# Selective scan, top-two mixture of experts, and attention over eight sequences

A Trainium2 kernel in Tile, and a series of changes to it. Each change is traced through the code, then its result is given.

`scan_moe_layer` walks 16 steps, two halves of 512 positions for each of eight batches, and runs the state scan on VectorE in 16 quads per step. Between scan pieces, `slot(t)` issues one unit of the 64-entry table `SLOTS`: projections for the coming step, and output projection, normalization, gating and experts for the finished one, sharing three `mm` PSUM banks. Units yield reads with a delay in slots, and `slot` issues the reads that are due before it starts its own unit. `attention_layer` then computes row maxima 24 steps ahead of the scores, while the generators `prep` and `normalize` are advanced in pieces for the neighbouring batches. Code order on TensorE, ScalarE, VectorE and GpSimd is kept by `tc.manual_schedule`, and semaphores are generated from the reads and writes recorded in that order.

## The inputs

The reference program's inputs, by name, type and shape:

~~~text
L0_attn_hidden_states: float32 [8, 1024, 256]
L0_attn_w_in: float32 [1024, 256]
L0_attn_w_conv: float32 [512, 1, 4]
L0_attn_w_xproj: float32 [96, 512]
L0_attn_w_dt: float32 [512, 64]
L0_attn_b_dt: float32 [512]
L0_attn_A_log: float32 [512, 16]
L0_attn_D: float32 [512]
L0_attn_w_out: float32 [256, 512]
L0_ffn_W_qkv: float32 [256, 768]
L0_ffn_b_qkv: float32 [768]
L0_ffn_W_gate: float32 [256, 8]
L0_ffn_b_gate: float32 [8]
L0_ffn_W_experts: float32 [8, 256, 256]
L0_ffn_b_experts: float32 [8, 256]
~~~

## The kernel

This version passes the check below.

~~~python
from contextlib import ExitStack
import concourse.bass as bass
import concourse.tile as tile
from concourse import mybir
from concourse._compat import with_exitstack
from concourse.masks import make_identity
F32 = mybir.dt.float32
F32R = mybir.dt.float32r
AF = mybir.ActivationFunctionType
ALU = mybir.AluOpType
AX = mybir.AxisListType
PSUM = bass.MemoryType.PSUM
DRAM = bass.MemoryType.DRAM
P = 128
H = 256
DIN = 512
NS = 16
R = 64
KC = 4
CH = DIN // P
HK = H // P
LT = 512
NH = 16
HD = 16
NE = 8
EPS = 1e-5
def step(gen):
    if gen is not None:
        next(gen, None)
def drain(gen):
    if gen is not None:
        for _ in gen:
            pass
SLOTS = """
- pt0 pt1 e13 e14 ph0 ph1 po0
po1 po2 po3 ph2 ph3 pc0 pc1 e15
- - - yt0 yt1 pc2 pc3 pg
- px0 px1 - - pr0 pr1 -
- - - - e0 pd0 pd1 gt
- e1 bi0 e2 bi1 pd2 pd3 e3
- e4 e5 e6 - pr2 pr3 e7
- e8 e9 e10 - e11 e12 -
""".split()
@with_exitstack
def scan_moe_layer(
    ctx, tc, ident, x, w_in, w_conv, w_x, w_dt, b_dt, a_log, d_skip, w_out, sel, rep,
    w_gate, b_gate, w_exp, b_exp, acc, x2T,
):
    nc = tc.nc
    NB, L, _ = x.shape
    NSTEP = L // LT
    TT = LT // P
    NM, NR, ND = 4, 4, 32
    ORDER = (0, 2, 1, 3)
    wp = ctx.enter_context(tc.tile_pool(name="s_w", bufs=1))
    p1 = ctx.enter_context(tc.tile_pool(name="s_1", bufs=1))
    p2 = ctx.enter_context(tc.tile_pool(name="s_2", bufs=2))
    p5 = ctx.enter_context(tc.tile_pool(name="s_5", bufs=5))
    p6 = ctx.enter_context(tc.tile_pool(name="s_6", bufs=6))
    ps_y = ctx.enter_context(tc.tile_pool(name="s_psy", bufs=1, space=PSUM))
    ps_a = ctx.enter_context(tc.tile_pool(name="s_psa", bufs=3, space=PSUM))
    ps_b = ctx.enter_context(tc.tile_pool(name="s_psb", bufs=1, space=PSUM))
    ps_m = ctx.enter_context(tc.tile_pool(name="s_psm", bufs=3, space=PSUM))
    dp = ctx.enter_context(tc.tile_pool(name="s_dram", bufs=2, space=DRAM))
    steps = [(b, s) for b in range(NB) for s in range(NSTEP)]
    NSTEPS, QUADS = len(steps), CH * 4
    K = NSTEPS * QUADS
    work = [{} for _ in steps]
    quads = {}
    def load_x(i, tag):
        b, s = steps[i]
        pool = p1 if tag == "xp" else p2
        t = work[i][tag] = pool.tile([P, TT, H], F32, tag=tag, name=f"{tag}_{b}_{s}")
        nc.sync.dma_start(t, x[b, s * LT : (s + 1) * LT, :].rearrange("(t p) h -> p t h", p=P))
    load_x(0, "xp")
    wi = wp.tile([P, HK, 2 * DIN], F32, name="wi")
    nc.sync.dma_start(wi, w_in.rearrange("(k p) d -> p k d", p=P))
    wc = wp.tile([P, CH, NR], F32, name="wc")
    nc.sync.dma_start(wc, w_conv)
    sl = wp.tile([P, ND], F32, name="sl")
    nc.sync.dma_start(sl, sel)
    wx = wp.tile([P, CH, R + 48], F32, name="wx")
    nc.vector.memset(wx, 0.0)
    wxr = w_x.rearrange("(c p) r -> p c r", p=P)
    nc.sync.dma_start(wx[:, :, 0 : R + NS], wxr[:, :, 0 : R + NS])
    nc.sync.dma_start(wx[:, :, R + 32 : R + 48], wxr[:, :, R + NS : R + 2 * NS])
    wd = wp.tile([R, DIN], F32, name="wd")
    nc.sync.dma_start(wd, w_dt)
    bd = wp.tile([P, CH], F32, name="bd")
    nc.sync.dma_start(bd, b_dt)
    dd = wp.tile([P, CH], F32, name="dd")
    nc.sync.dma_start(dd, d_skip)
    am = wp.tile([P, CH, 4, NR], F32, name="am")
    nc.sync.dma_start(am.rearrange("p c g r -> p (c g r)"), a_log)
    wo = wp.tile([P, CH, H], F32, name="wo")
    nc.sync.dma_start(wo, w_out.rearrange("(c p) h -> p c h", p=P))
    rp = wp.tile([R + NS, 2, P], F32, name="rp")
    nc.sync.dma_start(rp[R : R + NS].rearrange("n g p -> n (g p)"), rep)
    cw = wp.tile([P, CH, NR, ND], F32, name="cw")
    for c in range(CH):
        for r in range(NR):
            nc.vector.tensor_scalar_mul(cw[:, c, r, :], sl, wc[:, c, r : r + 1])
    amf = am.rearrange("p c g r -> p (c g r)")
    nc.scalar.activation(amf, amf, AF.Exp)
    nc.vector.tensor_scalar_mul(amf, amf, -1.0)
    dg = wp.tile([P, CH, P], F32, name="dg")
    for c in range(CH):
        nc.vector.tensor_scalar_mul(dg[:, c, :], ident, dd[:, c : c + 1])
    half = wp.tile([P, TT], F32, name="half")
    nc.gpsimd.memset(half, -0.5)
    zero = wp.tile([P, KC - 1], F32, name="zero")
    nc.gpsimd.memset(zero, 0.0)
    wg = wp.tile([P, HK, NE], F32, name="wg")
    nc.sync.dma_start(wg, w_gate.rearrange("(k p) e -> p k e", p=P))
    bg = wp.tile([1, NE], F32, name="bg")
    nc.sync.dma_start(bg, b_gate.unsqueeze(0))
    one = wp.tile([1, P], F32, name="one")
    nc.gpsimd.memset(one, 1.0)
    be = wp.tile([NE, H], F32, name="be")
    nc.sync.dma_start(be, b_exp)
    we = wp.tile([P, HK, NE, H], F32, name="we")
    lower = wp.tile([P, NE, NE], F32, name="lower")
    nc.gpsimd.memset(lower, 1.0)
    nc.gpsimd.affine_select(
        out=lower, in_=lower, compare_op=ALU.is_gt, fill=0.0, base=0,
        pattern=[[1, NE], [-1, NE]], channel_multiplier=0,
    )
    state = wp.tile([P, CH, 4, NR], F32, name="state")
    def bank(name):
        return ps_m.tile([P, LT], F32, tag="mm", name=name)
    def transposed(name, xt, k):
        pt = bank(name)
        for t in range(TT):
            nc.tensor.transpose(pt[:, t * P : (t + 1) * P], xt[:, t, k * P : (k + 1) * P], ident)
        return pt
    def unit_pt(i, k):
        o = work[i]
        pt = transposed(f"pt_{i}_{k}", o["xp"], k)
        if k == 0:
            o["xT"] = p1.tile([P, HK, LT], F32, tag="xT", name=f"xT_{i}")
        yield 2, lambda: nc.scalar.copy(o["xT"][:, k, :], pt)
    def project(name, i, col):
        pr = bank(name)
        for k in range(HK):
            nc.tensor.matmul(pr, wi[:, k, col : col + P], work[i]["xT"][:, k, :], start=(k == 0), stop=(k == HK - 1))
        return pr
    def load_taps(i, c):
        b, s = steps[i]
        t = work[i]["hx", c] = p2.tile([P, NR, LT], F32, tag="hx", name=f"hx_{i}_{c}")
        src = work[i]["hd"][c].rearrange("(r d) t -> d r t", d=ND)
        for k in range(KC):
            nc.sync.dma_start(t[ND * k : ND * k + ND], src[:, :, s * LT + k : s * LT + k + LT])
    def unit_ph(i, c):
        b, s = steps[i]
        o = work[i]
        ph = project(f"ph_{i}_{c}", i, c * P)
        if c == 0:
            o["hd"] = work[i - 1]["hd"] if s else dp.tile([CH, P, KC - 1 + L], F32, tag="hd", name=f"hd_{b}")
        def read():
            hs = p2.tile([P, LT], F32, tag="hs", name=f"hs_{i}_{c}")
            nc.scalar.copy(hs, ph)
            if s == 0:
                nc.sync.dma_start(o["hd"][c, :, 0 : KC - 1], zero)
            nc.sync.dma_start(o["hd"][c, :, KC - 1 + s * LT : KC - 1 + (s + 1) * LT], hs)
            if c < 2:
                load_taps(i, c)
        yield 2, read
    def unit_pc(i, c):
        o = work[i]
        pc = o["pc", c] = bank(f"pc_{i}_{c}")
        hx = o.pop(("hx", c))
        for r in range(NR):
            nc.tensor.matmul(pc[ND * r : ND * r + ND, :], cw[:, c, r, :], hx[:, r, :], start=True, stop=True)
        if c < 2:
            load_taps(i, c + 2)
        def read():
            for d in (c - 1, c):
                o["u", d] = p6.tile([P, LT], F32, tag="u", name=f"u_{i}_{d}")
                nc.scalar.activation(o["u", d], o.pop(("pc", d)), AF.Silu)
        if c % 2:
            yield 2, read
    def unit_px(i, j):
        o = work[i]
        if j == 0:
            o["px"] = bank(f"px_{i}")
        px = o["px"]
        for c in (2 * j, 2 * j + 1):
            nc.tensor.matmul(px[: R + 48, :], wx[:, c, :], o["u", c], start=(c == 0), stop=(c == CH - 1))
        def read():
            xd = o["xd"] = p2.tile([R + 48, LT], F32, tag="xd", name=f"xd_{i}")
            nc.scalar.copy(xd, px[: R + 48, :])
            bc = o["bc"] = dp.tile([2, NS, LT], F32, tag="bc", name=f"bc_{i}")
            for a in range(2):
                nc.sync.dma_start(bc[a], xd[R + 32 * a : R + 32 * a + NS, :])
        if j:
            yield 2, read
    def unit_pd(i, c):
        o = work[i]
        pd = o["pd", c] = bank(f"pd_{i}_{c}")
        nc.tensor.matmul(pd, wd[:, c * P : (c + 1) * P], o["xd"][0:R, :], start=True, stop=True)
        def read():
            for d in (c - 1, c):
                du = p2.tile([P, 2, LT], F32, tag="du", name=f"du_{i}_{d}")
                nc.scalar.activation(du[:, 0, :], o.pop(("pd", d)), AF.Softplus, bias=bd[:, d : d + 1])
                nc.gpsimd.tensor_mul(du[:, 1, :], du[:, 0, :], o["u", d])
                dl = o["dl", d] = dp.tile([P, 2, LT], F32, tag=f"dl{d}", name=f"dl_{i}_{d}")
                nc.sync.dma_start(dl, du)
        if c % 2:
            yield 2, read
    def unit_pr(i, c):
        o = work[i]
        o["pr", c] = project(f"pr_{i}_{c}", i, DIN + c * P)
        if c == 0:
            o["g"] = p2.tile([P, CH, LT], F32, tag="g", name=f"g_{i}")
        def read():
            for d in (c - 1, c):
                nc.scalar.activation(o["g"][:, d, :], o.pop(("pr", d)), AF.Silu)
        if c % 2:
            yield 2, read
    def unit_po(i, t):
        o = work[i]
        xt = o["xf"]
        if t == 0:
            for key, shape in (("mv", [P, TT, 2]), ("rs", [P, TT]), ("nm", [P, TT])):
                o[key] = p1.tile(shape, F32, tag=f"ln_{key}", name=f"{key}_s{i}")
        mv, rs, nm = o["mv"], o["rs"], o["nm"]
        po = bank(f"po_{i}_{t}")
        for c in range(CH):
            nc.tensor.matmul(
                po[:, 0:H], o["g"][:, c, t * P : (t + 1) * P], wo[:, c, :], start=(c == 0), stop=(c == CH - 1)
            )
        def read():
            nc.vector.tensor_add(xt[:, t, :], po[:, 0:H], xt[:, t, :])
            st = p2.tile([P, 6], F32, tag="ln_st", name=f"st_s{i}_{t}")
            nc.vector.bn_stats(st, xt[:, t, :])
            nc.vector.bn_aggr(mv[:, t, :], st)
        def scale():
            nc.gpsimd.tensor_scalar_add(rs, mv[:, :, 1], EPS)
            nc.gpsimd.tensor_tensor(rs, rs, half, ALU.pow)
            nc.gpsimd.tensor_mul(nm, mv[:, :, 0], rs)
            nc.gpsimd.tensor_scalar_mul(nm, nm, -1.0)
        def apply():
            for j in (t - 1, t):
                nc.scalar.activation(xt[:, j, :], xt[:, j, :], AF.Identity, bias=nm[:, j : j + 1], scale=rs[:, j : j + 1])
        yield 2, read
        if t == TT - 1:
            yield 2, scale
        if t % 2:
            yield 9 - t // 2, apply
    def unit_yt(i, k):
        b, s = steps[i]
        o = work[i]
        pt = transposed(f"yt_{i}_{k}", o["xf"], k)
        if k == 0:
            o["yT"] = p1.tile([P, HK, LT], F32, tag="yT", name=f"yT_{i}")
        def read():
            nc.scalar.copy(o["yT"][:, k, :], pt)
            if k == HK - 1:
                nc.sync.dma_start(x2T[b][:, :, s * LT : (s + 1) * LT], o["yT"])
        yield 2, read
    def unit_pg(i, _):
        o = work[i]
        pg = bank(f"pg_{i}")[:, 0 : TT * NE].rearrange("p (t e) -> p t e", e=NE)
        for t in range(TT):
            for k in range(HK):
                nc.tensor.matmul(
                    pg[:, t, :], o["yT"][:, k, t * P : (t + 1) * P], wg[:, k, :], start=(k == 0), stop=False
                )
            nc.tensor.matmul(pg[:, t, :], one, bg, start=False, stop=True)
        full = [P, TT, NE, NE]
        lg = p1.tile([P, TT, NE], F32, tag="lg", name=f"lg_{i}")
        mx = p1.tile([P, TT], F32, tag="gmx", name=f"gmx_{i}")
        ex = p1.tile([P, TT, NE], F32, tag="gex", name=f"gex_{i}")
        sm = p1.tile([P, TT, 1], F32, tag="gsm", name=f"gsm_{i}")
        pairs = p1.tile([P, 2] + full[1:], F32, tag="gp", name=f"gp_{i}")
        gt, eq = pairs[:, 0], pairs[:, 1]
        rk = p1.tile([P, TT, NE], F32, tag="grk", name=f"grk_{i}")
        cb = o["cb"] = p1.tile([P, TT, NE], F32, tag="gcb", name=f"gcb_{i}")
        def logits():
            nc.scalar.copy(lg, pg)
            nc.vector.tensor_reduce(mx, pg, AX.X, ALU.max, negate=True)
        def compare():
            for t in range(TT):
                nc.scalar.activation(ex[:, t, :], pg[:, t, :], AF.Exp, bias=mx[:, t : t + 1], accum_out=sm[:, t, :])
            other = lg.unsqueeze(2).to_broadcast(full)
            own = pg.unsqueeze(3).to_broadcast(full)
            nc.vector.tensor_tensor(gt, other, own, ALU.is_gt)
            nc.vector.tensor_tensor(eq, other, own, ALU.is_equal)
        def ties():
            nc.vector.reciprocal(sm, sm)
            nc.gpsimd.tensor_mul(eq, eq, lower.unsqueeze(1).to_broadcast(full))
            nc.gpsimd.tensor_add(gt, gt, eq)
        def rank():
            nc.vector.tensor_reduce(rk, gt, AX.X, ALU.add)
        def chosen():
            nc.gpsimd.tensor_scalar(rk, rk, 1.5, None, ALU.is_lt)
            nc.gpsimd.tensor_mul(ex, ex, sm.to_broadcast([P, TT, NE]))
            nc.gpsimd.tensor_mul(cb, rk, ex)
        yield 2, logits
        yield 3, compare
        yield 4, ties
        yield 8, rank
        yield 9, chosen
    def unit_gt(i, _):
        o = work[i]
        pc = bank(f"pgt_{i}")
        for t in range(TT):
            nc.tensor.matmul(pc[:NE, t * P : (t + 1) * P], o["cb"][:, t, :], ident, start=True, stop=True)
        def read():
            o["cT"] = p1.tile([NE, LT], F32, tag="gp", name=f"gcT_{i}")
            nc.scalar.copy(o["cT"], pc[:NE, :])
        yield 2, read
    def unit_bi(i, t2):
        o = work[i]
        pe = bank(f"pbi_{i}_{t2}").rearrange("p (e f) -> p e f", e=2)
        for j in range(2):
            t = 2 * t2 + j
            nc.tensor.matmul(pe[:, j, :], o["cT"][:, t * P : (t + 1) * P], be, start=True, stop=True)
        xt = o["xf"][:, 2 * t2 : 2 * t2 + 2, :]
        yield 2, lambda: nc.vector.tensor_add(xt, pe, xt)
    def unit_e(i, n):
        b, s = steps[i]
        o = work[i]
        t, e2 = divmod(n, NE // 2)
        xt = o["xf"]
        pe = bank(f"pe_{i}_{n}")
        for k in range(HK):
            nc.tensor.matmul(
                pe, o["yT"][:, k, t * P : (t + 1) * P],
                we[:, k, 2 * e2 : 2 * e2 + 2, :].rearrange("p e f -> p (e f)"),
                start=(k == 0), stop=(k == HK - 1),
            )
        def read():
            for j in range(2):
                e = 2 * e2 + j
                nc.vector.scalar_tensor_tensor(
                    xt[:, t, :], pe[:, j * H : (j + 1) * H], o["cb"][:, t, e : e + 1], xt[:, t, :], ALU.mult, ALU.add
                )
            if n == 2 * NE - 1:
                nc.sync.dma_start(acc[b][s * LT : (s + 1) * LT, :].rearrange("(t p) h -> p t h", p=P), xt)
        yield 2, read
    ahead = {"pt": unit_pt, "ph": unit_ph, "pc": unit_pc, "px": unit_px, "pd": unit_pd, "pr": unit_pr}
    behind = {"po": unit_po, "yt": unit_yt, "pg": unit_pg, "gt": unit_gt, "bi": unit_bi, "e": unit_e}
    due = {}
    def slot(t):
        i, j = divmod(t, len(SLOTS))
        if j == 8 and 0 <= i + 2 < NSTEPS:
            load_x(i + 2, "xp")
        if j == 2 and 0 < i <= NSTEPS:
            load_x(i - 1, "xf")
        for read in due.pop(t, ()):
            read()
        name = SLOTS[j].rstrip("0123456789")
        n = int(SLOTS[j][len(name) :] or 0)
        reads = ()
        if name in ahead and i + 1 < NSTEPS:
            reads = ahead[name](i + 1, n)
        elif name in behind:
            m = i - 2 if name == "e" and j < 16 else i - 1
            if 0 <= m < NSTEPS:
                reads = behind[name](m, n)
        for later, read in reads:
            due.setdefault(t + later, []).append(read)
    def place(k):
        i, cj = divmod(k, QUADS)
        c, j = divmod(cj, 4)
        return i, c, ORDER[j], work[i]
    def copy_b(k):
        i, c, g, o = place(k)
        pb = quads["b", k] = ps_b.tile([P, LT], F32, tag="pb", name=f"pb_{k}")
        nc.tensor.matmul(pb, rp[R : R + NS, g, :], o["xd"][R : R + NS, :], start=True, stop=True)
    def load_bc(i, g):
        o = work[i]
        for a, tag in ((0, "bt"), (1, "ct")):
            if a == 1 or g > 1:
                t = o[tag, g] = p1.tile([P, LT], F32, tag=f"{tag}{g}", name=f"{tag}_{i}_{g}")
                for m in range(NM):
                    row = o["bc"][a, 4 * m + g : 4 * m + g + 1]
                    nc.sync.dma_start(t[ND * m : ND * m + ND], row.to_broadcast([ND, LT]))
    def load_chunk(i, c):
        t = work[i]["ex", c] = p2.tile([P, NR, 2, LT], F32, tag="ex", name=f"ex_{i}_{c}")
        src = work[i].pop(("dl", c)).rearrange("(r d) a t -> d r (a t)", d=ND)
        for m in range(NM):
            nc.sync.dma_start(t[ND * m : ND * m + ND].rearrange("d r a t -> d r (a t)"), src)
    def exp(n):
        k, r = divmod(n, NR)
        if k >= K:
            return
        i, c, g, o = place(k)
        da = quads[k, r] = ps_a.tile([P, LT], F32, tag="da", name=f"da_{n}")
        nc.scalar.activation(da, o["ex", c][:, r, 0, :], AF.Exp, scale=am[:, c, g, r : r + 1])
    def times_b(k):
        if k >= K:
            return
        i, c, g, o = place(k)
        t = quads[k] = p5.tile([P, NR, LT], F32, tag="dz", name=f"dz_{k}")
        full = [P, NR, LT]
        if g < 2:
            nc.vector.tensor_mul(t, o["ex", c][:, :, 1, :], quads.pop(("b", k)).unsqueeze(1).to_broadcast(full))
        else:
            nc.gpsimd.tensor_mul(t, o["ex", c][:, :, 1, :], o["bt", g].unsqueeze(1).to_broadcast(full))
    def times_c(k):
        i, c, g, o = place(k)
        t = quads[k]
        nc.gpsimd.tensor_mul(t, t, o["ct", g].unsqueeze(1).to_broadcast([P, NR, LT]))
    def sum_states(k):
        i, c, g, o = place(k)
        if g == ORDER[0]:
            y = o["y"] = ps_y.tile([P, LT], F32, tag="y", name=f"y_{i}_{c}")
            nc.tensor.matmul(y, dg[:, c, :], o.pop(("u", c)), start=True, stop=True)
        y, t = o["y"], quads.pop(k)
        for r in range(NR):
            nc.tensor.matmul(
                y[ND * r : ND * r + ND, :], sl, t[:, r, :], start=False, stop=True, skip_group_check=True
            )
    def gate(k):
        i, c, g, o = place(k)
        if g == ORDER[-1]:
            nc.vector.tensor_mul(o["g"][:, c, :], o["y"], o["g"][:, c, :])
    eng = mybir.EngineType
    with tc.manual_schedule(engines={eng.PE, eng.Activation, eng.DVE, eng.Pool}):
        for t in range(-len(SLOTS), 0):
            slot(t)
        load_chunk(0, 0)
        for g in ORDER:
            load_bc(0, g)
        load_chunk(0, 1)
        for k in range(HK):
            nc.sync.dma_start(we[:, k], w_exp[:, k * P : (k + 1) * P, :].rearrange("e p f -> p e f"))
        copy_b(0)
        times_b(0)
        copy_b(2)
        times_b(1)
        exp(0)
        exp(1)
        for k in range(K + 2):
            i, cj = divmod(k, QUADS)
            if cj > 12 and i + 1 < NSTEPS:
                load_bc(i + 1, ORDER[cj - 13])
            if cj == 0 and 0 < i < NSTEPS:
                load_bc(i, ORDER[3])
            for r in range(NR):
                if k < K:
                    _, c, g, _ = place(k)
                    da, t = quads.pop((k, r)), quads[k]
                    nc.vector.tensor_tensor_scan(
                        t[:, r, :], da, t[:, r, :],
                        0.0 if steps[i][1] == 0 else state[:, c, g, r : r + 1], ALU.mult, ALU.add,
                    )
                    exp(NR * k + r + 2)
                if r == 0 and 0 <= k - 2 < K:
                    sum_states(k - 2)
                if r == 1:
                    times_b(k + 2)
                    if cj % 4 == 3 and k // 4 + 2 < CH * NSTEPS:
                        load_chunk(*divmod(k // 4 + 2, CH))
                if r == 2 and 0 <= k - 2 < K:
                    gate(k - 2)
                if r == 3:
                    if k % 2 == 0 and k + 4 < K:
                        copy_b(k + 4)
                    if k < K:
                        if steps[i][1] + 1 < NSTEP:
                            nc.scalar.copy(state[:, c, g, :], quads[k][:, :, LT - 1])
                        times_c(k)
                slot(NR * k + r)
        for t in range(NR * (K + 2), len(SLOTS) * (NSTEPS + 1) + 18):
            slot(t)
@with_exitstack
def attention_layer(ctx, tc, ident, acc_in, x2T, w_qkv, b_qk, b_v, out):
    nc = tc.nc
    NB = len(acc_in)
    S = acc_in[0].shape[0]
    NT = S // P
    QB = 512
    NQ = S // QB
    TQ = QB // P
    NP = NH // 2
    HC = P // HD
    KS = 4 * HD
    RING = 3
    LEAD = 24
    TILES = 2 * NT
    PIECES = 24
    VW = HD + 1
    wp = ctx.enter_context(tc.tile_pool(name="a_w", bufs=1))
    p1 = ctx.enter_context(tc.tile_pool(name="a_1", bufs=1))
    p2 = ctx.enter_context(tc.tile_pool(name="a_2", bufs=2))
    p3 = ctx.enter_context(tc.tile_pool(name="a_3", bufs=3))
    p5 = ctx.enter_context(tc.tile_pool(name="a_5", bufs=5))
    ps_s = ctx.enter_context(tc.tile_pool(name="a_pss", bufs=3, space=PSUM))
    ps_a = ctx.enter_context(tc.tile_pool(name="a_psa", bufs=1, space=PSUM))
    ps_m = ctx.enter_context(tc.tile_pool(name="a_psm", bufs=1, space=PSUM))
    dp = ctx.enter_context(tc.tile_pool(name="a_dram", bufs=2, space=DRAM))
    wr = wp.tile([P, HK, 3 * H], F32, name="wr")
    nc.sync.dma_start(wr, w_qkv.rearrange("(k p) f -> p k f", p=P))
    bqk = wp.tile([P, 2, H // P], F32, name="bqk")
    nc.sync.dma_start(bqk, b_qk)
    bv = wp.tile([P, H], F32, name="bv")
    nc.sync.dma_start(bv, b_v.partition_broadcast(P))
    half = wp.tile([P, NT], F32, name="ahalf")
    nc.gpsimd.memset(half, -0.5)
    vaug = []
    for i in range(2):
        t = wp.tile([P, NT, NH * VW + 32 - VW], F32, name=f"vaug{i}")
        nc.gpsimd.memset(t, 1.0)
        vaug.append(t)
    qmx, kmx, qst, kst = [], [], [], []
    for i in range(RING):
        qmx.append(wp.tile([P, S], F32R, name=f"qmx{i}"))
        kmx.append(wp.tile([P, S], F32R, name=f"kmx{i}"))
        qst.append(wp.tile([KS + 2, 2, S], F32R, name=f"qst{i}"))
        t = wp.tile([KS + 2, 2, S], F32R, name=f"kst{i}")
        nc.gpsimd.memset(t[KS : KS + 2].bitcast(F32), 1.0)
        kst.append(t)
    def prep(b, o):
        acc = p2.tile([P, NT, H], F32, tag="acc", name=f"acc_{b}")
        nc.sync.dma_start(acc, acc_in[b].rearrange("(t p) h -> p t h", p=P))
        o["acc"] = acc
        xT = p2.tile([P, HK, S], F32, tag="xT", name=f"axT_{b}")
        nc.sync.dma_start(xT, x2T[b])
        yield
        yield
        o["d"] = []
        for c in range(H // P):
            d = dp.tile([2, P, 2, 2, S], F32, tag=f"qk{c}", name=f"qk_{b}_{c}")
            o["d"].append(d)
            for a in range(2):
                for q in range(NQ):
                    pq = ps_m.tile([P, QB], F32, tag="mm", name=f"pq_{b}_{c}_{a}_{q}")
                    for k in range(HK):
                        nc.tensor.matmul(
                            pq, wr[:, k, a * H + c * P : a * H + (c + 1) * P], xT[:, k, q * QB : (q + 1) * QB],
                            start=(k == 0), stop=(k == HK - 1),
                        )
                    hl = p3.tile([P, 2, QB], F32R, tag="hl", name=f"hl_{b}_{c}_{a}_{q}")
                    nc.scalar.activation(hl[:, 0, :], pq, AF.Identity, bias=bqk[:, a, c : c + 1])
                    nc.vector.scalar_tensor_tensor(
                        hl[:, 1, :], pq, bqk[:, a, c : c + 1], hl[:, 0, :].bitcast(F32), ALU.add, ALU.subtract
                    )
                    for i in range(2):
                        dst = d[a, :, :, i, :] if a == 0 else d[a, :, i, :, :]
                        nc.sync.dma_start(dst[:, :, q * QB : (q + 1) * QB], hl.bitcast(F32))
                    yield
        va = vaug[b % 2]
        o["v"] = va
        for t2 in range(NT // 2):
            pv = ps_m.tile([P, 2, H], F32, tag="mm", name=f"pv_{b}_{t2}")
            for j in range(2):
                t = 2 * t2 + j
                for k in range(HK):
                    nc.tensor.matmul(
                        pv[:, j, :], xT[:, k, t * P : (t + 1) * P], wr[:, k, 2 * H :],
                        start=(k == 0), stop=(k == HK - 1),
                    )
            for j in range(2):
                nc.vector.tensor_add(
                    va[:, 2 * t2 + j, 0 : NH * VW].rearrange("p (h d) -> p h d", d=VW)[:, :, 0:HD],
                    pv[:, j, :].rearrange("p (h d) -> p h d", d=HD), bv.rearrange("p (h d) -> p h d", d=HD),
                )
            yield
    pairs = [(b, p) for b in range(NB) for p in range(NP)]
    work = [{} for _ in range(NB)]
    def rows_of(i, a):
        b, p = pairs[i]
        c, r = divmod(2 * p, HC)
        return work[b]["d"][c][a, HD * r : HD * r + 2 * HD].rearrange("d i j s -> (d i j) s")
    def load_max(i):
        if i < len(pairs):
            for a, t in ((0, qmx[i % RING]), (1, kmx[i % RING])):
                nc.sync.dma_start(t.bitcast(F32), rows_of(i, a))
    def load_pair(i):
        if i < len(pairs):
            for a, t in ((0, qst[i % RING]), (1, kst[i % RING])):
                for hh in range(2):
                    nc.sync.dma_start(t[0:KS, hh, :].bitcast(F32), rows_of(i, a)[KS * hh : KS * hh + KS])
    def maxima():
        def insert(i, mn):
            pt = ps_m.tile([P, P], F32, tag="mm", name=f"pm_{i}")
            nc.tensor.transpose(pt[:TILES, :], mn, ident)
            mr = p2.tile([TILES, 2, P], F32R, tag="mr", name=f"mr_{i}")
            nc.scalar.copy(mr[:, 0, :], pt[:TILES, :])
            nc.vector.tensor_sub(mr[:, 1, :], pt[:TILES, :], mr[:, 0, :].bitcast(F32))
            for hh in range(2):
                for l in range(2):
                    nc.sync.dma_start(
                        qst[i % RING][KS + l : KS + l + 1, hh, :].bitcast(F32),
                        mr[hh * NT : (hh + 1) * NT, l, :].bitcast(F32),
                    )
        mn = None
        for i, (b, p) in enumerate(pairs):
            qt_, kt_ = qmx[i % RING], kmx[i % RING]
            mh = p2.tile([P, 2, NT, NQ], F32, tag="mh", name=f"mh_{b}_{p}")
            for t in range(NT):
                for kh in range(NQ):
                    s = ps_s.tile([P, 2, QB], F32, tag="s", name=f"sm_{b}_{p}_{t}_{kh}")
                    for hh in range(2):
                        rows = slice(KS * hh, KS * hh + KS)
                        nc.tensor.matmul(
                            s[:, hh, :], qt_[rows, t * P : (t + 1) * P], kt_[rows, kh * QB : (kh + 1) * QB],
                            start=True, stop=True,
                        )
                    nc.vector.tensor_reduce(mh[:, :, t, kh], s, AX.X, ALU.max)
                    if i and t == 1 and kh == 0:
                        insert(i - 1, mn)
                    yield
            mn = p2.tile([P, TILES], F32, tag="mn", name=f"mn_{b}_{p}")
            nc.vector.tensor_reduce(mn.rearrange("p (h t) -> p h t", h=2), mh, AX.X, ALU.max, negate=True)
            load_max(i + RING)
        yield
        insert(i, mn)
        yield
    live = {}
    def score(n):
        i, m = divmod(n, TILES)
        kt, hh = divmod(m, 2)
        qt_, kt_ = qst[i % RING], kst[i % RING]
        s = ps_s.tile([P, S], F32, tag="s", name=f"sc_{i}_{kt}_{hh}")
        for q in range(NQ):
            cols = slice(q * QB, (q + 1) * QB)
            nc.tensor.matmul(s[:, cols], kt_[:, hh, kt * P : (kt + 1) * P], qt_[:, hh, cols], start=True, stop=True)
        e = live[n] = p5.tile([P, S], F32, tag="es", name=f"es_{i}_{kt}_{hh}")
        nc.scalar.activation(e, s, AF.Exp, scale=HD**-0.5)
        if m == TILES - 1:
            load_pair(i + RING)
    def weigh(n):
        i, m = divmod(n, TILES)
        kt = m // 2
        b, p = pairs[i]
        va = work[b]["v"]
        if kt == 0:
            live["av"] = ps_a.tile([P, QB], F32, tag="av", name=f"av_{i}")
        av = live["av"]
        es = [live.pop(n), live.pop(n + 1)]
        for q in range(NQ):
            for hh in range(2):
                j, h = 2 * q + hh, 2 * p + hh
                nc.tensor.matmul(
                    av[32 * j : 32 * j + 32, :], va[:, kt, VW * h : VW * h + 32],
                    es[hh][:, q * QB : (q + 1) * QB], start=(kt == 0), stop=(kt == NT - 1),
                )
        if kt == NT - 1:
            avs = live["avs"] = p2.tile([P, QB], F32, tag="avs", name=f"avs_{i}")
            nc.scalar.copy(avs, av)
    def collect(i):
        b, p = pairs[i]
        avs, acc = live.pop("avs"), work[b]["acc"]
        pt = ps_m.tile([P, TQ, NQ, 2, 32], F32, tag="mm", name=f"pa_{i}")
        for t in range(TQ):
            nc.tensor.transpose(
                pt[:, t].rearrange("p q h s -> p (q h s)"), avs[:, t * P : (t + 1) * P], ident
            )
        rc = p2.tile([P, TQ, NQ, 2, 1], F32, tag="rc", name=f"rc_{i}")
        nc.vector.reciprocal(rc, pt[:, :, :, :, HD : HD + 1])
        ot = p2.tile([P, NQ, TQ, 2, HD], F32, tag="ot", name=f"ot_{i}")
        for q in range(NQ):
            nc.vector.tensor_mul(
                ot[:, q], pt[:, :, q, :, 0:HD], rc[:, :, q].to_broadcast([P, TQ, 2, HD])
            )
        dst = acc[:, :, 2 * HD * p : 2 * HD * (p + 1)]
        nc.gpsimd.tensor_add(dst, dst, ot.rearrange("p q t h d -> p (q t) (h d)"))
    def normalize(b):
        acc = work[b]["acc"]
        mv = p2.tile([P, NT, 2], F32, tag="ln_mv", name=f"mv_a{b}")
        for t in range(NT):
            st = p2.tile([P, 6], F32, tag="ln_st", name=f"st_a{b}_{t}")
            nc.vector.bn_stats(st, acc[:, t, :])
            nc.vector.bn_aggr(mv[:, t, :], st)
            if t % 2:
                yield
        ve = p2.tile([P, NT], F32, tag="ln_ve", name=f"ve_a{b}")
        nc.vector.tensor_scalar_add(ve, mv[:, :, 1], EPS)
        rs = p2.tile([P, NT], F32, tag="ln_rs", name=f"rs_a{b}")
        nc.gpsimd.tensor_tensor(rs, ve, half, ALU.pow)
        yield
        yield
        for t in range(NT):
            nc.vector.tensor_scalar(
                acc[:, t, :], acc[:, t, :], mv[:, t, 0:1], rs[:, t : t + 1], ALU.subtract, ALU.mult
            )
            if t % 2:
                yield
        nc.sync.dma_start(out[b].rearrange("(t p) h -> p t h", p=P), acc)
    drain(prep(0, work[0]))
    for i in range(RING):
        load_max(i)
        load_pair(i)
    ALL = TILES * len(pairs)
    PER = TILES * NP
    eng = mybir.EngineType
    with tc.manual_schedule(engines={eng.PE, eng.Activation, eng.DVE, eng.Pool}):
        mx = maxima()
        for _ in range(LEAD):
            step(mx)
        gens, due = [], 0.0
        for n in range(ALL + 7):
            b, m = divmod(n, PER)
            if m == 8 and b + 1 < NB:
                gens.append(prep(b + 1, work[b + 1]))
            if m == PER - LEAD - 2:
                while gens:
                    drain(gens.pop(0))
            due += PIECES / (PER - LEAD - 12)
            step(mx)
            if n % 2 == 0 and 0 <= n - 4 < ALL:
                weigh(n - 4)
            if n < ALL:
                score(n)
            done = (n - 6) // TILES - 1
            if (n - 6) % TILES == 0 and 0 <= done < len(pairs):
                collect(done)
                if done % NP == NP - 1:
                    gens.insert(0, normalize(done // NP))
            elif gens and due >= 1.0:
                due = min(due - 1.0, 1.0)
                if next(gens[0], gens) is gens:
                    gens.pop(0)
        while gens:
            drain(gens.pop(0))
@with_exitstack
def tile_kernel(
    ctx: ExitStack, tc, x, w_in, w_conv, w_x, w_dt, b_dt, a_log, d_skip, w_out, sel, rep,
    w_qkv, b_qk, b_v, w_gate, b_gate, w_exp, b_exp, out,
):
    nc = tc.nc
    cpool = ctx.enter_context(tc.tile_pool(name="const", bufs=1))
    dpool = ctx.enter_context(tc.tile_pool(name="x2", bufs=1, space=DRAM))
    ident = cpool.tile([P, P], F32, name="ident")
    make_identity(nc, ident)
    NB, L, _ = x.shape
    acc = [dpool.tile([L, H], F32, tag=f"acc_{b}", name=f"acc_d{b}") for b in range(NB)]
    x2T = [dpool.tile([P, HK, L], F32, tag=f"x2T_{b}", name=f"x2T_d{b}") for b in range(NB)]
    scan_moe_layer(
        tc, ident, x, w_in, w_conv, w_x, w_dt, b_dt, a_log, d_skip, w_out, sel, rep,
        w_gate, b_gate, w_exp, b_exp, acc, x2T,
    )
    attention_layer(tc, ident, acc, x2T, w_qkv, b_qk, b_v, out)
def kernel(**inputs):
    import numpy as np
    import concourse.bacc as bacc
    from concourse.bass_utils import run_bass_kernel_spmd
    i = {k.removeprefix("L0_attn_").removeprefix("L0_ffn_"): np.asarray(v) for k, v in inputs.items()}
    b_qkv = i["b_qkv"]
    laid = {
        "x": i["hidden_states"],
        "w_in": i["w_in"].T,
        "w_conv": i["w_conv"].reshape(CH, 4, 32, KC).transpose(3, 2, 0, 1).reshape(P, CH, 4),
        "w_x": i["w_xproj"].T,
        "w_dt": i["w_dt"].T,
        "b_dt": i["b_dt"].reshape(CH, P).T,
        "a_log": i["A_log"].reshape(CH, 4, 32, 4, 4).transpose(3, 2, 0, 4, 1).reshape(P, CH * 16),
        "d_skip": i["D"].reshape(CH, P).T,
        "w_out": i["w_out"].T,
        "sel": np.tile(np.eye(32, dtype=np.float32), (4, 1)),
        "rep": np.repeat(np.eye(NS, dtype=np.float32).reshape(NS, 4, 4)[:, :, :2].transpose(0, 2, 1), 32, axis=2).reshape(NS, 2 * P),
        "w_qkv": i["W_qkv"],
        "b_qk": b_qkv[: 2 * H].reshape(2, H // P, P).transpose(2, 0, 1),
        "b_v": b_qkv[2 * H :],
        "w_gate": i["W_gate"],
        "b_gate": i["b_gate"],
        "w_exp": i["W_experts"],
        "b_exp": i["b_experts"],
    }
    nc = bacc.Bacc("TRN2", target_bir_lowering=False, num_devices=1)
    arrays, args = {}, []
    for name, a in laid.items():
        a = np.ascontiguousarray(a)
        arrays[f"in_{name}"] = a
        args.append(nc.dram_tensor(f"in_{name}", a.shape, mybir.dt.from_np(a.dtype), kind="ExternalInput").ap())
    out = nc.dram_tensor("out_0", laid["x"].shape, F32, kind="ExternalOutput").ap()
    with tile.TileContext(nc) as tc:
        tile_kernel(tc, *args, out)
    r = run_bass_kernel_spmd(nc, [arrays], core_ids=[0])
    return r.results[0]["out_0"]
~~~

## The check

Each version is built for the chip and then run in the instruction-level simulator with its race detector on. The run must end, and the outputs must be finite and agree with the reference within bounds. A version can fail by a data race (a PSUM bank conflict among them), a semaphore race, a deadlock, NaN or inf, wrong values, a read of memory that it has not written, or a refusal by the build. The simulator fills memory that was never written with NaN and refuses most reads of bytes that still belong to an earlier tile. Tile gives a tile its slot at its first write; tiles of one tag take their slots in the order in which the code first writes them, while other ready work may be reordered; a deadlock over slots is found when the kernel is built.

## Change 1, to the kernel above

~~~diff
--- before.py
+++ after.py
@@ -244,9 +244,9 @@
                 nc.scalar.activation(xt[:, j, :], xt[:, j, :], AF.Identity, bias=nm[:, j : j + 1], scale=rs[:, j : j + 1])
         yield 2, read
         if t == TT - 1:
-            yield 2, scale
+            yield 3, scale
         if t % 2:
-            yield 9 - t // 2, apply
+            yield 10 - (TT - 1 - t) // 2, apply
     def unit_yt(i, k):
         b, s = steps[i]
         o = work[i]
@@ -272,8 +272,8 @@
         mx = p1.tile([P, TT], F32, tag="gmx", name=f"gmx_{i}")
         ex = p1.tile([P, TT, NE], F32, tag="gex", name=f"gex_{i}")
         sm = p1.tile([P, TT, 1], F32, tag="gsm", name=f"gsm_{i}")
-        pairs = p1.tile([P, 2] + full[1:], F32, tag="gp", name=f"gp_{i}")
-        gt, eq = pairs[:, 0], pairs[:, 1]
+        gt = p1.tile(full, F32, tag="ggt", name=f"ggt_{i}")
+        eq = p1.tile(full, F32, tag="geq", name=f"geq_{i}")
         rk = p1.tile([P, TT, NE], F32, tag="grk", name=f"grk_{i}")
         cb = o["cb"] = p1.tile([P, TT, NE], F32, tag="gcb", name=f"gcb_{i}")
         def logits():
@@ -307,7 +307,7 @@
         for t in range(TT):
             nc.tensor.matmul(pc[:NE, t * P : (t + 1) * P], o["cb"][:, t, :], ident, start=True, stop=True)
         def read():
-            o["cT"] = p1.tile([NE, LT], F32, tag="gp", name=f"gcT_{i}")
+            o["cT"] = p1.tile([NE, LT], F32, tag="gcT", name=f"gcT_{i}")
             nc.scalar.copy(o["cT"], pc[:NE, :])
         yield 2, read
     def unit_bi(i, t2):
~~~

The `scale` and `apply` pieces of `unit_po` move to other slots, and the shared `gp` tile is split into `ggt`, `geq` and `gcT`. Two things are to be checked: whether both `apply` calls are issued before `unit_yt` transposes the rows of `xf` they normalize, and whether the three separate tags still fit in SBUF beside the other pools.

`po1` stands at slot 8 and `po3` at slot 10. With `TT` = 4, `yield 10 - (TT - 1 - t) // 2, apply` places rows 0 and 1 at 8 + 9 = 17, but rows 2 and 3 at 10 + 10 = 20. `yt0` at slot 19 transposes all four row tiles, so it takes rows 2 and 3 before they are normalized. That is a fault of values, which only a run could show.

SBUF is settled earlier, when the pools are placed. `gp` held 2,048 bytes per partition; `ggt`, `geq` and `gcT` hold 1,024 + 1,024 + 2,048 = 4,096. Before any padding, `const` takes 512, `s_w` 40,284, `s_1` 27,232 + 2,048 = 29,280, `s_2` 90,160 and `s_5` 40,960, together 201,196.

The Trainium skill's page on SBUF gives 224 KiB less 16 KiB of descriptor scratch, 212,992 bytes. That leaves at most 11,796, while the six 2,048-byte `u` slots of `s_6`, the last SBUF pool opened, need 12,288. The build stops there, before the misplaced `apply` can matter.

Verdict: the build refuses it.

Result: the version was refused by the build.

~~~text
ValueError: Not enough space for pool "s_6" with 12 kb per partition, max_allocated=0 in MemoryType.SB. There was 11.21875 kb per partition left
  Pool allocated at kernel.py:59
  line 772, in kernel: tile_kernel(tc, *args, out)
~~~

## Change 2, to the kernel above

~~~diff
--- before.py
+++ after.py
@@ -147,21 +147,21 @@
     def load_taps(i, c):
         b, s = steps[i]
         t = work[i]["hx", c] = p2.tile([P, NR, LT], F32, tag="hx", name=f"hx_{i}_{c}")
-        src = work[i]["hd"][c].rearrange("(r d) t -> d r t", d=ND)
+        src = work[i]["hd", c].rearrange("(r d) t -> d r t", d=ND)
         for k in range(KC):
             nc.sync.dma_start(t[ND * k : ND * k + ND], src[:, :, s * LT + k : s * LT + k + LT])
     def unit_ph(i, c):
         b, s = steps[i]
         o = work[i]
         ph = project(f"ph_{i}_{c}", i, c * P)
-        if c == 0:
-            o["hd"] = work[i - 1]["hd"] if s else dp.tile([CH, P, KC - 1 + L], F32, tag="hd", name=f"hd_{b}")
+        hd = work[i - 1]["hd", c] if s else dp.tile([P, KC - 1 + L], F32, tag=f"hd{c}", name=f"hd_{b}_{c}")
+        o["hd", c] = hd
         def read():
             hs = p2.tile([P, LT], F32, tag="hs", name=f"hs_{i}_{c}")
             nc.scalar.copy(hs, ph)
             if s == 0:
-                nc.sync.dma_start(o["hd"][c, :, 0 : KC - 1], zero)
-            nc.sync.dma_start(o["hd"][c, :, KC - 1 + s * LT : KC - 1 + (s + 1) * LT], hs)
+                nc.sync.dma_start(hd[:, 0 : KC - 1], zero)
+            nc.sync.dma_start(hd[:, KC - 1 + s * LT : KC - 1 + (s + 1) * LT], hs)
             if c < 2:
                 load_taps(i, c)
         yield 2, read
~~~

The single DRAM tile `hd` of all channel chunks becomes four tiles, one per chunk, tagged `hd0` to `hd3`. Two things are to be checked: whether each `load_taps(i, c)` is issued after the writes to its own chunk's `hd` tile, and whether steps with `s > 0` find the tile of the same batch and chunk in `work[i - 1]`.

For chunks 0 and 1, `read` in `unit_ph` issues the writes to `hd` and then calls `load_taps(i, c)`. For chunks 2 and 3 the call is `load_taps(i, c + 2)` in `unit_pc`. `ph2` and `ph3` stand at slots 11 and 12, so their reads are due at 13 and 14; `slot` runs `due.pop(t, ())` before its unit, so the writes of `ph2` precede `pc0` at 13 and those of `ph3` precede `pc1` at 14. Each `read` closes over the `hd` of its own call, and the recorded write makes the taps of that chunk wait.

`steps` numbers (b, s) as i = 2b + s, so with `s` = 1 `work[i - 1]` is (b, 0). `o["hd", c]` was stored there 64 slots earlier and no line pops it. Step s = 0 fills columns 0 to 514 and s = 1 fills 515 to 1026; the taps of s = 1 read 512 to 1026, all written. Batch b + 2 first writes its own `hd` tiles at step 2b + 4, after the taps of step 2b + 1.

Verdict: it passes the check.

Result: the version passed the check.

## Change 3, on top of change 2

~~~diff
--- before.py
+++ after.py
@@ -32,14 +32,14 @@
         for _ in gen:
             pass
 SLOTS = """
-- pt0 pt1 e13 e14 ph0 ph1 po0
-po1 po2 po3 ph2 ph3 pc0 pc1 e15
-- - - yt0 yt1 pc2 pc3 pg
-- px0 px1 - - pr0 pr1 -
-- - - - e0 pd0 pd1 gt
+ph1 e12 ph2 e13 ph3 e14 e15 po0
+po1 po2 po3 - - pc0 pc1 -
+- - - yt0 yt1 pr0 pr1 pg
+- - - - - pc2 pc3 -
+- px0 px1 - e0 pd0 pd1 gt
 - e1 bi0 e2 bi1 pd2 pd3 e3
 - e4 e5 e6 - pr2 pr3 e7
-- e8 e9 e10 - e11 e12 -
+- e8 e9 pt0 pt1 e10 e11 ph0
 """.split()
 @with_exitstack
 def scan_moe_layer(
@@ -344,7 +344,7 @@
     due = {}
     def slot(t):
         i, j = divmod(t, len(SLOTS))
-        if j == 8 and 0 <= i + 2 < NSTEPS:
+        if j == 8 and 0 < i + 2 < NSTEPS:
             load_x(i + 2, "xp")
         if j == 2 and 0 < i <= NSTEPS:
             load_x(i - 1, "xf")
@@ -353,8 +353,10 @@
         name = SLOTS[j].rstrip("0123456789")
         n = int(SLOTS[j][len(name) :] or 0)
         reads = ()
-        if name in ahead and i + 1 < NSTEPS:
-            reads = ahead[name](i + 1, n)
+        if name in ahead:
+            m = i + 2 if name in ("pt", "ph") and j >= 56 else i + 1
+            if 0 <= m < NSTEPS:
+                reads = ahead[name](m, n)
         elif name in behind:
             m = i - 2 if name == "e" and j < 16 else i - 1
             if 0 <= m < NSTEPS:
@@ -419,7 +421,7 @@
             nc.vector.tensor_mul(o["g"][:, c, :], o["y"], o["g"][:, c, :])
     eng = mybir.EngineType
     with tc.manual_schedule(engines={eng.PE, eng.Activation, eng.DVE, eng.Pool}):
-        for t in range(-len(SLOTS), 0):
+        for t in range(-len(SLOTS) - 8, 0):
             slot(t)
         load_chunk(0, 0)
         for g in ORDER:
~~~

The slot table is rearranged so that `pt0`, `pt1` and `ph0` run at the end of the preceding period, with eight more slots before the main loop. Two things are to be checked: whether the single `xp` and `xT` buffers are free and filled when those units run two steps ahead, and whether each of the three `mm` banks is read before its reuse.

`load_x(i + 2, "xp")` runs at slot 8 of period i, and that step's `pt0` and `pt1` at 59 and 60 of the same period. The previous `xp` was transposed at 59 and 60 of period i − 1. Step 0 is loaded before all slots, and the eight added slots, j = 56 to 63 of period −2, hold its `pt0`, `pt1` and `ph0`. `xT` is last read by `pr3` at 54; its copies come at 61 and 62, and `ph0` reads it at 63. `ph1` to `ph3` follow at 0, 2 and 4 with m = i + 1, the same step.

`slot` issues due reads before its unit. Single units are read two slots later, so the run from 57 through 10 holds two banks at once. The fullest places are `pr0`, `pr1`, `pg` at 21 to 23, with `yt0` and `yt1` read at 21 and 22, and `pd0`, `pd1`, `gt` at 37 to 39, with `px` read at 36 and `e0` at 38. Slots 47 and 55 also hold three. `compare` last reads `pg` at 26, before `pc2` at 29. No fourth bank is ever wanted.

Verdict: it passes the check.

Result: the version passed the check.

## Change 4, on top of change 3

~~~diff
--- before.py
+++ after.py
@@ -483,7 +483,7 @@
     RING = 3
     LEAD = 24
     TILES = 2 * NT
-    PIECES = 24
+    PIECES = 42
     VW = HD + 1
     wp = ctx.enter_context(tc.tile_pool(name="a_w", bufs=1))
     p1 = ctx.enter_context(tc.tile_pool(name="a_1", bufs=1))
@@ -664,25 +664,24 @@
     def normalize(b):
         acc = work[b]["acc"]
         mv = p2.tile([P, NT, 2], F32, tag="ln_mv", name=f"mv_a{b}")
+        yield
         for t in range(NT):
             st = p2.tile([P, 6], F32, tag="ln_st", name=f"st_a{b}_{t}")
             nc.vector.bn_stats(st, acc[:, t, :])
             nc.vector.bn_aggr(mv[:, t, :], st)
-            if t % 2:
-                yield
-        ve = p2.tile([P, NT], F32, tag="ln_ve", name=f"ve_a{b}")
-        nc.vector.tensor_scalar_add(ve, mv[:, :, 1], EPS)
+            yield
         rs = p2.tile([P, NT], F32, tag="ln_rs", name=f"rs_a{b}")
-        nc.gpsimd.tensor_tensor(rs, ve, half, ALU.pow)
+        nc.gpsimd.tensor_scalar_add(rs, mv[:, :, 1], EPS)
+        nc.gpsimd.tensor_tensor(rs, rs, half, ALU.pow)
         yield
-        yield
-        for t in range(NT):
-            nc.vector.tensor_scalar(
-                acc[:, t, :], acc[:, t, :], mv[:, t, 0:1], rs[:, t : t + 1], ALU.subtract, ALU.mult
-            )
-            if t % 2:
-                yield
-        nc.sync.dma_start(out[b].rearrange("(t p) h -> p t h", p=P), acc)
+        dst = out[b].rearrange("(t p) h -> p t h", p=P)
+        for t2 in range(NT // 2):
+            for t in (2 * t2, 2 * t2 + 1):
+                nc.gpsimd.tensor_scalar(
+                    acc[:, t, :], acc[:, t, :], mv[:, t, 0:1], rs[:, t : t + 1], ALU.subtract, ALU.mult
+                )
+            nc.sync.dma_start(dst[:, 2 * t2 : 2 * t2 + 2, :], acc[:, 2 * t2 : 2 * t2 + 2, :])
+            yield
     drain(prep(0, work[0]))
     for i in range(RING):
         load_max(i)
~~~

`normalize` is cut into more pieces, its final arithmetic moves to GpSimd, its store is split, and `PIECES` rises to 42. Two things are to be checked: whether the faster pace lets `prep` write all of `d[0]` before `load_max` reads the next batch, and whether no `acc`, `qk` or `vaug` buffer is overwritten while the earlier batch still needs it.

`normalize` yields 14 times and ends on its 15th call; `prep` spends calls 16 and 17 on bare yields and writes the four pieces of `d[0]` in 18 to 21. `normalize` enters at m = 6. At m = 7 `due` is large from idle iterations, and `min(due - 1.0, 1.0)` leaves 1.0; then it gains 42/92 = 0.457 per iteration. Twenty further calls need 1 + 0.457(m − 7) ≥ 20, so call 21 falls at m = 49; the `collect` turns at 22 and 38 only carry `due` over. `maxima` leads by 24 steps, which puts `load_max` for the next batch's first pair at n = 128(b + 1) − 56, m = 72, after `d[0]`.

In batch b, `prep(b + 1)` reuses the `acc` and `vaug` buffers of batch b − 1. The last `acc` store is in call 14, before the load in call 16, and the recorded reads order them. The last `qk` read is `load_pair` of pair 8b − 1, issued in `score` at n = 16(8b − 4) + 15 = 128b − 49. The last `weigh` on that `vaug` is at n = 128b + 2, while `prep` first writes `vaug` in call 26, past m = 49. Nothing still needed is overwritten.

Verdict: it passes the check.

Result: the version passed the check.

## Change 5, to the kernel above

~~~diff
--- before.py
+++ after.py
@@ -32,14 +32,14 @@
         for _ in gen:
             pass
 SLOTS = """
-- pt0 pt1 e13 e14 ph0 ph1 po0
-po1 po2 po3 ph2 ph3 pc0 pc1 e15
-- - - yt0 yt1 pc2 pc3 pg
+- pt0 pt1 - - ph0 ph1 ph2
+ph3 po0 po1 po2 po3 pc0 pc1 -
+- yt0 yt1 - pg pc2 pc3 -
 - px0 px1 - - pr0 pr1 -
-- - - - e0 pd0 pd1 gt
-- e1 bi0 e2 bi1 pd2 pd3 e3
-- e4 e5 e6 - pr2 pr3 e7
-- e8 e9 e10 - e11 e12 -
+- - e0 e1 gt pd0 pd1 e2
+- bi0 e3 bi1 e4 pd2 pd3 e5
+- e6 e7 e8 e9 pr2 pr3 e10
+- e11 e12 e13 e14 e15 - -
 """.split()
 @with_exitstack
 def scan_moe_layer(
@@ -106,8 +106,6 @@
     dg = wp.tile([P, CH, P], F32, name="dg")
     for c in range(CH):
         nc.vector.tensor_scalar_mul(dg[:, c, :], ident, dd[:, c : c + 1])
-    half = wp.tile([P, TT], F32, name="half")
-    nc.gpsimd.memset(half, -0.5)
     zero = wp.tile([P, KC - 1], F32, name="zero")
     nc.gpsimd.memset(zero, 0.0)
     wg = wp.tile([P, HK, NE], F32, name="wg")
@@ -220,33 +218,22 @@
     def unit_po(i, t):
         o = work[i]
         xt = o["xf"]
-        if t == 0:
-            for key, shape in (("mv", [P, TT, 2]), ("rs", [P, TT]), ("nm", [P, TT])):
-                o[key] = p1.tile(shape, F32, tag=f"ln_{key}", name=f"{key}_s{i}")
-        mv, rs, nm = o["mv"], o["rs"], o["nm"]
         po = bank(f"po_{i}_{t}")
         for c in range(CH):
             nc.tensor.matmul(
                 po[:, 0:H], o["g"][:, c, t * P : (t + 1) * P], wo[:, c, :], start=(c == 0), stop=(c == CH - 1)
             )
         def read():
-            nc.vector.tensor_add(xt[:, t, :], po[:, 0:H], xt[:, t, :])
+            nc.vector.tensor_add(po[:, 0:H], po[:, 0:H], xt[:, t, :])
             st = p2.tile([P, 6], F32, tag="ln_st", name=f"st_s{i}_{t}")
-            nc.vector.bn_stats(st, xt[:, t, :])
-            nc.vector.bn_aggr(mv[:, t, :], st)
-        def scale():
-            nc.gpsimd.tensor_scalar_add(rs, mv[:, :, 1], EPS)
-            nc.gpsimd.tensor_tensor(rs, rs, half, ALU.pow)
-            nc.gpsimd.tensor_mul(nm, mv[:, :, 0], rs)
-            nc.gpsimd.tensor_scalar_mul(nm, nm, -1.0)
-        def apply():
-            for j in (t - 1, t):
-                nc.scalar.activation(xt[:, j, :], xt[:, j, :], AF.Identity, bias=nm[:, j : j + 1], scale=rs[:, j : j + 1])
+            nc.vector.bn_stats(st, po[:, 0:H])
+            mv = po[:, H : H + 2]
+            nc.vector.bn_aggr(mv, st)
+            rs = p2.tile([P, 2], F32, tag="ln_rs", name=f"rs_s{i}_{t}")
+            nc.vector.tensor_scalar(rs[:, 0:1], mv[:, 1:2], EPS, -0.5, ALU.add, ALU.pow)
+            nc.vector.tensor_scalar(rs[:, 1:2], mv[:, 0:1], rs[:, 0:1], -1.0, ALU.mult, ALU.mult)
+            nc.scalar.activation(xt[:, t, :], po[:, 0:H], AF.Identity, bias=rs[:, 1:2], scale=rs[:, 0:1])
         yield 2, read
-        if t == TT - 1:
-            yield 2, scale
-        if t % 2:
-            yield 9 - t // 2, apply
     def unit_yt(i, k):
         b, s = steps[i]
         o = work[i]
@@ -272,8 +259,8 @@
         mx = p1.tile([P, TT], F32, tag="gmx", name=f"gmx_{i}")
         ex = p1.tile([P, TT, NE], F32, tag="gex", name=f"gex_{i}")
         sm = p1.tile([P, TT, 1], F32, tag="gsm", name=f"gsm_{i}")
-        pairs = p1.tile([P, 2] + full[1:], F32, tag="gp", name=f"gp_{i}")
-        gt, eq = pairs[:, 0], pairs[:, 1]
+        gt = p1.tile(full, F32, tag="ggt", name=f"ggt_{i}")
+        eq = p1.tile(full, F32, tag="geq", name=f"geq_{i}")
         rk = p1.tile([P, TT, NE], F32, tag="grk", name=f"grk_{i}")
         cb = o["cb"] = p1.tile([P, TT, NE], F32, tag="gcb", name=f"gcb_{i}")
         def logits():
@@ -307,7 +294,7 @@
         for t in range(TT):
             nc.tensor.matmul(pc[:NE, t * P : (t + 1) * P], o["cb"][:, t, :], ident, start=True, stop=True)
         def read():
-            o["cT"] = p1.tile([NE, LT], F32, tag="gp", name=f"gcT_{i}")
+            o["cT"] = p1.tile([NE, LT], F32, tag="gcT", name=f"gcT_{i}")
             nc.scalar.copy(o["cT"], pc[:NE, :])
         yield 2, read
     def unit_bi(i, t2):
@@ -355,10 +342,8 @@
         reads = ()
         if name in ahead and i + 1 < NSTEPS:
             reads = ahead[name](i + 1, n)
-        elif name in behind:
-            m = i - 2 if name == "e" and j < 16 else i - 1
-            if 0 <= m < NSTEPS:
-                reads = behind[name](m, n)
+        elif name in behind and 0 < i <= NSTEPS:
+            reads = behind[name](i - 1, n)
         for later, read in reads:
             due.setdefault(t + later, []).append(read)
     def place(k):
@@ -464,7 +449,7 @@
                             nc.scalar.copy(state[:, c, g, :], quads[k][:, :, LT - 1])
                         times_c(k)
                 slot(NR * k + r)
-        for t in range(NR * (K + 2), len(SLOTS) * (NSTEPS + 1) + 18):
+        for t in range(NR * (K + 2), len(SLOTS) * (NSTEPS + 1) + 12):
             slot(t)
 @with_exitstack
 def attention_layer(ctx, tc, ident, acc_in, x2T, w_qkv, b_qk, b_v, out):
~~~

The slot table is rearranged, layer normalization is done per tile from the `po` bank with statistics kept in PSUM, and the `gp` tile is split. Two things are to be checked: whether the normalized `xf` is complete before `unit_yt` transposes it, and whether the SBUF pools still fit with `ggt`, `geq` and `gcT` beside a double-buffered `xf`.

`po0` to `po3` now stand at slots 9 to 12, and each `read` comes two slots later, ending with the `nc.scalar.activation` that writes `xt[:, t, :]`. The last one is issued at slot 14. `yt0` and `yt1` stand at 17 and 18, so all four row tiles are normalized before they are transposed, and the recorded writes make TensorE wait for ScalarE.

Per partition and before padding, `s_w` loses `half` and holds 40,268 bytes. `s_1` loses 64 bytes of `ln_mv`, `ln_rs` and `ln_nm`; `gp` of 2,048 becomes `ggt` 1,024, `geq` 1,024 and `gcT` 2,048, since a tile on eight partitions still reserves its bytes on all. That makes 29,216. `s_2` gains two 8-byte `ln_rs` slots and, with two `xf` of 4,096, holds 90,176; `s_5` has 40,960 and `const` 512.

The sum is 201,132. The Trainium skill's page on SBUF leaves 224 − 16 = 208 KiB, 212,992 bytes, so at most 11,860 remain. `s_6`, opened last, asks for six `u` slots of 2,048 bytes, 12,288. It cannot be placed, and the build ends.

Verdict: the build refuses it.

Result: the version was refused by the build.

~~~text
ValueError: Not enough space for pool "s_6" with 12 kb per partition, max_allocated=0 in MemoryType.SB. There was 11.28125 kb per partition left
  Pool allocated at kernel.py:59
  line 757, in kernel: tile_kernel(tc, *args, out)
~~~

## Change 6, to the kernel above

~~~diff
--- before.py
+++ after.py
@@ -32,14 +32,14 @@
         for _ in gen:
             pass
 SLOTS = """
-- pt0 pt1 e13 e14 ph0 ph1 po0
-po1 po2 po3 ph2 ph3 pc0 pc1 e15
-- - - yt0 yt1 pc2 pc3 pg
+- pt0 pt1 - - ph0 ph1 ph2
+ph3 po0 po1 po2 po3 pc0 pc1 -
+- yt0 yt1 - pg pc2 pc3 -
 - px0 px1 - - pr0 pr1 -
-- - - - e0 pd0 pd1 gt
-- e1 bi0 e2 bi1 pd2 pd3 e3
-- e4 e5 e6 - pr2 pr3 e7
-- e8 e9 e10 - e11 e12 -
+- - e0 e1 gt pd0 pd1 e2
+- bi0 e3 bi1 e4 pd2 pd3 e5
+- e6 e7 e8 e9 pr2 pr3 e10
+- e11 e12 e13 e14 e15 - -
 """.split()
 @with_exitstack
 def scan_moe_layer(
~~~

Only the slot table changes: the `ph2`, `ph3`, `po`, `yt`, `pg`, `gt`, `bi` and `e` units move so that every expert unit runs within one period. Two things are to be checked: whether `chosen` writes `cb` before `unit_gt` and the reads of `unit_e` use it, and whether both `apply` calls of `unit_po` come before `unit_yt` transposes `xf`.

`pg` stands at slot 20 and its `yield 9, chosen` puts the write of `cb` at slot 29. `e0` is at 34 with its read at 36, and `gt` is at 36, so every use of `cb` is issued after the write. All sixteen `e` units lie between 34 and 61, where `m` is `i - 1`, the same step.

`po1` is at slot 10 and `po3` at slot 12. `yield 9 - t // 2, apply` gives a delay of 9 for `t` = 1 and 8 for `t` = 3, so the two calls of `apply` are due at 19 and 20. `yt0` is at 17 and `yt1` at 18, and each transposes all four row tiles of `xf`. At that point `xf` holds the residual sum from the `po` reads at 11 to 14, with no mean subtracted and no scale applied.

The recorded order makes `apply` wait for the transposes, so no race arises; `yT` simply keeps unnormalized rows. The gate logits, every expert matmul and, through `x2T`, the queries, keys and values are computed from them, while the residual in `xf` is normalized afterwards. The outputs are finite and wrong.

Verdict: it gives wrong values.

Result: the version gave wrong values.

~~~text
output 0 (8, 1024, 256): relative error 2.224e-01 (under 2e-2 is asked for); farthest at (0, 628, 178): -3.060889482498169 for 0.7048172354698181
~~~

## Change 7, to the kernel above

~~~diff
--- before.py
+++ after.py
@@ -230,23 +230,16 @@
                 po[:, 0:H], o["g"][:, c, t * P : (t + 1) * P], wo[:, c, :], start=(c == 0), stop=(c == CH - 1)
             )
         def read():
-            nc.vector.tensor_add(xt[:, t, :], po[:, 0:H], xt[:, t, :])
+            nc.vector.tensor_add(po[:, 0:H], po[:, 0:H], xt[:, t, :])
             st = p2.tile([P, 6], F32, tag="ln_st", name=f"st_s{i}_{t}")
-            nc.vector.bn_stats(st, xt[:, t, :])
-            nc.vector.bn_aggr(mv[:, t, :], st)
-        def scale():
-            nc.gpsimd.tensor_scalar_add(rs, mv[:, :, 1], EPS)
-            nc.gpsimd.tensor_tensor(rs, rs, half, ALU.pow)
-            nc.gpsimd.tensor_mul(nm, mv[:, :, 0], rs)
-            nc.gpsimd.tensor_scalar_mul(nm, nm, -1.0)
-        def apply():
-            for j in (t - 1, t):
-                nc.scalar.activation(xt[:, j, :], xt[:, j, :], AF.Identity, bias=nm[:, j : j + 1], scale=rs[:, j : j + 1])
+            nc.vector.bn_stats(st, po[:, 0:H])
+            mv = po[:, H : H + 2]
+            nc.vector.bn_aggr(mv, st)
+            rs = p2.tile([P, 2], F32, tag="ln_rs", name=f"rs_s{i}_{t}")
+            nc.vector.tensor_scalar(rs[:, 0:1], mv[:, 1:2], EPS, -0.5, ALU.add, ALU.pow)
+            nc.vector.tensor_scalar(rs[:, 1:2], mv[:, 0:1], rs[:, 0:1], -1.0, ALU.mult, ALU.mult)
+            nc.scalar.activation(xt[:, t, :], po[:, 0:H], AF.Identity, bias=rs[:, 1:2], scale=rs[:, 0:1])
         yield 2, read
-        if t == TT - 1:
-            yield 2, scale
-        if t % 2:
-            yield 9 - t // 2, apply
     def unit_yt(i, k):
         b, s = steps[i]
         o = work[i]
@@ -272,8 +265,8 @@
         mx = p1.tile([P, TT], F32, tag="gmx", name=f"gmx_{i}")
         ex = p1.tile([P, TT, NE], F32, tag="gex", name=f"gex_{i}")
         sm = p1.tile([P, TT, 1], F32, tag="gsm", name=f"gsm_{i}")
-        pairs = p1.tile([P, 2] + full[1:], F32, tag="gp", name=f"gp_{i}")
-        gt, eq = pairs[:, 0], pairs[:, 1]
+        gt = p1.tile(full, F32, tag="ggt", name=f"ggt_{i}")
+        eq = p1.tile(full, F32, tag="geq", name=f"geq_{i}")
         rk = p1.tile([P, TT, NE], F32, tag="grk", name=f"grk_{i}")
         cb = o["cb"] = p1.tile([P, TT, NE], F32, tag="gcb", name=f"gcb_{i}")
         def logits():
~~~

`unit_po` now computes the sum, statistics and normalization per tile from the `po` bank, and `pairs` is split into `ggt` and `geq` while `gcT` keeps the tag `gp`. Two things are to be checked: whether the columns of `po` used for `mv` are written before they are read, and whether the SBUF pools still fit with the added tags.

The matmuls of `po` fill columns 0 to 255 of its bank. `mv = po[:, H : H + 2]` names columns 256 and 257, ending at byte 1,032 of 2,048. `nc.vector.bn_aggr(mv, st)` writes both, and the two `tensor_scalar` lines that read them follow it on the same engine with the dependency recorded. The columns are written before use.

The tag `gp` stays at 2,048 bytes per partition, since `gcT` is `[NE, LT]` with 512 four-byte columns. `ggt` and `geq` come beside it, 4 × 8 × 8 × 4 = 1,024 bytes each, so `s_1` grows from 27,232 to 29,280; `ln_mv`, `ln_rs` and `ln_nm` are still requested there. `s_2` gains two 8-byte `ln_rs` slots and reaches 90,176.

With `const` 512, `s_w` 40,284 and `s_5` 40,960, the sum before padding is 201,212. By the Trainium skill's page on SBUF, 224 KiB less 16 KiB of scratch is 212,992, so at most 11,780 bytes remain. The last pool, `s_6`, wants six `u` slots of 2,048, 12,288 bytes. The allocation fails while the kernel is built.

Verdict: the build refuses it.

Result: the version was refused by the build.

~~~text
ValueError: Not enough space for pool "s_6" with 12 kb per partition, max_allocated=0 in MemoryType.SB. There was 11.15625 kb per partition left
  Pool allocated at kernel.py:59
  line 765, in kernel: tile_kernel(tc, *args, out)
~~~
